# A change to a kernel

A Trainium2 kernel in raw Bass. Each change is traced through the code before it is run; then its result is given, and at the end why.

## The inputs

The reference program's inputs, by name, type and shape:

~~~text
x: float32 [1, 128, 256]
ctx_1024: float32 [1, 12544, 256]
mask_BxS2_bk1: bool [1, 12544]
mask_BxS2_ff1: float32 [1, 12544]
mask_BxSxS2_ik1: int32 [1, 128, 12544]
L0_xattn_w_kv: float32 [256, 2048]
L0_xattn_w_q: float32 [256, 1024]
L0_xattn_w_out1: float32 [1024, 256]
L0_xattn_w_out2: float32 [256, 256]
L0_xattn_gamma: float32 [256]
L0_attn_decay_logit: float32 []
L0_attn_out_scale: float32 []
L0_attn_q_scale: float32 [256]
L0_attn_k_scale: float32 [256]
L0_ffn_router_w: float32 [16, 256]
L0_ffn_router_bias: float32 [16]
L0_ffn_bank_mag: float32 [16, 256, 512]
L0_ffn_bank_freq: float32 [16, 256, 512]
L0_ffn_bank_phase: float32 [16, 512]
L0_ffn_bank_down: float32 [16, 512, 256]
L0_ffn_norm_w: float32 [256]
L1_xattn_Wq: float32 [256, 512]
L1_xattn_Wkv: float32 [256, 1024]
L1_xattn_Wo: float32 [512, 256]
L1_xattn_ln_x_g: float32 [256]
L1_xattn_ln_x_b: float32 [256]
L1_xattn_ln_l_g: float32 [256]
L1_xattn_ln_l_b: float32 [256]
L1_xattn_ln_o_g: float32 [256]
L1_xattn_ln_o_b: float32 [256]
L1_attn_ln_g: float32 [256]
L1_attn_ln_b: float32 [256]
L1_attn_mh_g: float32 [8, 64]
L1_attn_mh_b: float32 [8, 64]
L1_attn_W_up_l: float32 [512, 256]
L1_attn_b_up_l: float32 [512]
L1_attn_W_up_r: float32 [512, 256]
L1_attn_b_up_r: float32 [512]
L1_attn_W_down: float32 [256, 512]
L1_attn_b_down: float32 [256]
L1_attn_conv_w: float32 [4]
L1_attn_conv_b: float32 []
L1_attn_W_skip: float32 [512, 512]
L1_attn_b_skip: float32 [512]
L1_attn_W_i: float32 [8, 512]
L1_attn_b_i: float32 [8]
L1_attn_W_f: float32 [8, 512]
L1_attn_b_f: float32 [8]
L1_attn_W_o: float32 [512, 512]
L1_attn_b_o: float32 [512]
L1_attn_W_q: float32 [512, 512]
L1_attn_b_q: float32 [512]
L1_attn_W_k: float32 [512, 512]
L1_attn_b_k: float32 [512]
L1_attn_W_v: float32 [512, 512]
L1_attn_b_v: float32 [512]
L1_ffn_wr: float32 [256]
L1_ffn_br: float32 []
L1_ffn_W1: float32 [8, 256, 1024]
L1_ffn_b1: float32 [8, 1024]
L1_ffn_W2: float32 [8, 1024, 256]
L1_ffn_b2: float32 [8, 256]
L2_xattn_wq: float32 [256, 256]
L2_xattn_wk: float32 [256, 256]
L2_xattn_wv: float32 [256, 256]
L2_xattn_ln_gamma: float32 [256]
L2_xattn_ln_beta: float32 [256]
L2_xattn_dense_w: float32 [256, 256]
L2_xattn_dense_b: float32 [256]
L2_attn_W_qkv: float32 [256, 768]
L2_attn_W_o: float32 [256, 256]
L2_ffn_gate_w: float32 [8, 256]
L2_ffn_fc1_w: float32 [8, 1024, 256]
L2_ffn_fc1_b: float32 [8, 1, 1024]
L2_ffn_fc2_w: float32 [8, 1024, 256]
L2_ffn_fc2_b: float32 [8, 1, 256]
L3_attn_Wq: float32 [256, 256]
L3_attn_bq: float32 [256]
L3_attn_Wk: float32 [256, 256]
L3_attn_bk: float32 [256]
L3_attn_Wv: float32 [256, 256]
L3_attn_bv: float32 [256]
L3_attn_Wo: float32 [256, 256]
L3_attn_bo: float32 [256]
L3_ffn_g_info: float32 [12, 2, 256]
L3_ffn_W_qkv: float32 [256, 768]
L3_ffn_W_proj: float32 [256, 256]
L3_ffn_b_proj: float32 [256]
~~~

## The kernel

This version passes the check below. Parts that the changes do not touch are left out, as marked.

~~~python
from contextlib import ExitStack
import concourse.bass as bass
from concourse import mybir
ALU = mybir.AluOpType
ACT = mybir.ActivationFunctionType
AX = mybir.AxisListType
F32 = mybir.dt.float32
I32 = mybir.dt.int32
F32R = mybir.dt.float32r
T = 128
D = 256
DC = D // 128
# ... lines 13 to 36 left out
        self.used = self.banks = self.used_fast = 0
# ... lines 38 to 40 left out
        for sem in Stage.resting:
# ... lines 42 to 46 left out
    def sb(self, name, shape, dt=F32):
        n = 1
        for d in shape[1:]:
            n *= d
        if dt == F32R:
            assert self.used_fast + n <= self.fast, f"{self.name}: no room for {name}"
            v = self.fast_arena[0:shape[0], self.used_fast:self.used_fast + n]
            self.used_fast += n
        else:
            assert self.used + n <= self.arena_size, f"{self.name}: no room for {name}"
            v = self.arena[0:shape[0], self.used:self.used + n]
            self.used += n
            if dt != F32:
                v = v.bitcast(dt)
        names = "abcd"[:len(shape) - 1]
        if len(names) > 1:
            v = v.rearrange(f"p ({' '.join(names)}) -> p {' '.join(names)}", **dict(zip(names, shape[1:])))
        return v
    def ps(self, name, banks=1):
        at = self.banks
        self.banks += banks
        assert self.banks <= 8, f"{self.name}: no bank for {name}"
        return self.psum[:, at, :] if banks == 1 else self.psum[:, at:at + banks, :]
    def sem(self, name):
        if name not in self.sems:
            self.sems[name] = self.nc.alloc_semaphore(f"{self.name}_{name}")
        return self.sems[name]
# ... lines 74 to 85 left out
def linker(eng, sem, base=0):
    count = [0]
    def link(ins):
        count[0] += 1
        ins.then_inc(sem, 1)
        eng.wait_ge(sem, base + count[0])
    link.count = count
    return link
def dve_moments(dve, link, src, st, mv, eps, done, again=None):
# ... lines 95 to 113 left out
    link(dve.scalar_tensor_tensor(out=r, in0=half, scalar=1.5, in1=r, op0=ALU.add, op1=ALU.mult))
    dve.tensor_scalar(dst, src, mv[:, 0:1], r, ALU.subtract, ALU.mult).then_inc(done, 1)
    dve.wait_ge(done, 1)
class NormX:
    def __init__(self, s, x, ident, ps):
        self.s, self.x, self.ident, self.ps = s, x, ident, ps
        self.st, self.mv = s.sb("x_st", [128, 6]), s.sb("x_mv", [128, 4])
        self.xn, self.xnT = s.sb("xn", [128, D]), s.sb("xnT", [128, DC, T])
    def dve(self, dve, link):
        s = self.s
        dve_moments(dve, link, self.x[:, :], self.st[:, :], self.mv, 1e-5, s.sem("x_var"))
        dve_rescale(dve, link, self.xn[:, :], self.x[:, :], self.mv, s.sem("x_var"), s.sem("x_std"), s.sem("xn"))
        dve.wait_ge(s.sem("xnT_ps"), 1)
        dve.tensor_copy(self.xnT[:, :, :], self.ps[:, 0:D].rearrange("p (c t) -> p c t", c=DC)).then_inc(s.sem("xnT"), 1)
    def act(self, act):
        s = self.s
        act.wait_ge(s.sem("x_var"), 1)
        act.activation(self.mv[:, 2:3], self.mv[:, 1:2], ACT.Sqrt).then_inc(s.sem("x_std"), 1)
    def pe(self, pe):
        s = self.s
        pe.wait_ge(s.sem("xn"), 1)
        for c in range(DC):
            mm = pe.transpose(self.ps[:, c * 128:(c + 1) * 128], self.xn[:, c * 128:(c + 1) * 128], self.ident[:, :])
        mm.then_inc(s.sem("xnT_ps"), 1)
def cols(ps, c=DC):
    return ps[:, 0:c * 128].rearrange("p (c t) -> p c t", c=c)
def finish(eng, ins, sem, n=1):
    ins.then_inc(sem, 1)
    eng.wait_ge(sem, n)
def pe_transposes(pe, ps, src, ident, n=DC):
    for c in range(n):
        mm = pe.transpose(ps[:, c * 128:(c + 1) * 128], src[:, c * 128:(c + 1) * 128], ident[:, :])
    return mm
def pe_dense(pe, out, lhsT, rhs, n=DC):
    for c in range(n):
        mm = pe.matmul(out, lhsT(c), rhs(c), start=(c == 0), stop=(c == n - 1))
    return mm
# ... lines 151 to 156 left out
        self.A = A
        s.hand_on(A, "raw_in", "mean_in", "rstd_in", "wq_in", "wk_in", "wv_in")
    def sp(self, sp):
        A = self.A
        raw, mean, rstd, weights = first_parts(A)
        sp.dma_start(raw, A["ctxT"][:, :, 0:CH]).then_inc(A["sems"]["raw_in"], 16)
        for name, dst in (("mean", mean), ("rstd", rstd)):
            sp.dma_start(dst, A["ctx_" + name][0:CH].partition_broadcast(128)).then_inc(A["sems"][name + "_in"], 16)
        for name, dst in zip(("wq", "wk", "wv"), weights):
            sp.dma_start(dst, A["L1_xattn_" + name]).then_inc(A["sems"][name + "_in"], 16)
class ProjectedAttention:
    HD = 64
    RING = 8
    def __init__(self, s, H, A, prefix, ident, scale, keysT_dram, mask_dram=None, tail=None, parts_dram=None, side=None,
                 norm_dram=None, decay=None):
        self.s, self.H, self.A, self.prefix, self.ident, self.scale = s, H, A, prefix, ident, scale
        self.keysT_dram, self.mask_dram, self.tail, self.parts_dram = keysT_dram, mask_dram, tail, parts_dram
        self.side, self.norm_dram, self.decay = side, norm_dram, decay
        self.P, self.E = H // 2, H * self.HD
        self.N = NCH + (1 if tail is not None else 0)
        self.M = self.P * self.N
        E, P = self.E, self.P
# ... lines 179 to 199 left out
        self.outT, self.acc = s.sb("outT", [128, T]), s.sb("acc", [128, H, self.HD])
# ... lines 201 to 236 left out
        self.slot = {use: i % 2 for i, use in enumerate(uses)}
        self.before = {use: uses[i - 2] for i, use in enumerate(uses) if i >= 2}
# ... lines 239 to 261 left out
        for name, dst in (("wk", self.wk_raw), ("wq", self.wq_raw)):
            sp.dma_start(dst, self.A[self.prefix + name]).then_inc(self.s.sem(name + "_in"), 16)
# ... lines 264 to 293 left out
        for name, dst, src in (("mean", self.mean, self.norm_dram[0]), ("rstd", self.rstd, self.norm_dram[1])):
            sp.dma_start(dst[:, :], src[n * CH:(n + 1) * CH].partition_broadcast(128)).then_inc(self.s.sem(name + "_in"), 16)
# ... lines 296 to 303 left out
    def pe_queries(self, pe, nxT, nxT_sem, count=1):
# ... lines 305 to 329 left out
        ps = self.pe_slot(pe, "k", m, i)
# ... lines 331 to 334 left out
        lo, width = self.halves(n)[i]
# ... lines 336 to 349 left out
        ps = self.pe_slot(pe, *use)
# ... lines 351 to 367 left out
        for i, (lo, width) in enumerate(self.halves(n)):
# ... lines 369 to 418 left out
        pe.transpose(self.ps_o, self.outT[:, :], self.ident[:, :]).then_inc(s.sem("turn"), 1)
# ... lines 420 to 456 left out
        lo, width = self.halves(m // self.P)[i]
# ... lines 458 to 462 left out
        ps = self.ps_kv[self.slot[use]]
# ... lines 464 to 501 left out
        act.wait_ge(s.sem(name + "_in"), 16)
# ... lines 503 to 568 left out
        lo, width = self.halves(m // self.P)[i]
# ... lines 570 to 613 left out
        dve.wait_ge(s.sem("turn"), m + 1)
# ... lines 615 to 620 left out
                                     op0=ALU.mult, op1=ALU.add).then_inc(s.sem("acc"), 1)
# ... lines 622 to 650 left out
        dve.wait_ge(s.sem("acc"), 2 * self.M)
# ... lines 652 to 736 left out
        mm.then_inc(s.sem("out_ps"), 1)
# ... lines 738 to 746 left out
        self.s, self.A = s, A
# ... lines 748 to 756 left out
        self.total, self.beta = s.sb("side_total", [128, 2, 130]), s.sb("side_beta", [128, D])
# ... lines 758 to 771 left out
        s, A = self.s, self.A
        for dst, src in ((self.g, "L2_xattn_ln_gamma"), (self.b, "L2_xattn_ln_beta")):
# ... lines 774 to 829 left out
        link = linker(dve, s.sem("side_steps"), 14 * n)
# ... lines 831 to 846 left out
        link = linker(dve, s.sem("row_steps"))
# ... lines 848 to 922 left out
        self.s, self.A = s, A
# ... lines 924 to 975 left out
    for name, dst, src in rows:
        sp.dma_start(dst[:, :], A[src].partition_broadcast(128)).then_inc(s.sem(name + "_in"), 16)
# ... lines 978 to 981 left out
                       pattern=[[-1, 128]], channel_multiplier=1).then_inc(s.sem("ident"), 1)
    pool.wait_ge(s.sem("ident"), 1)
    hm = A["head_mask"]
    pool.memset(hm[:, :], 1.0).then_inc(s.sem("ones"), 1)
    pool.wait_ge(s.sem("ones"), 1)
# ... lines 987 to 996 left out
                       pattern=[[1, 128]], channel_multiplier=-1).then_inc(s.sem("causal"), 1)
    pool.iota(A["iota16"][:, :], [[1, 16]], base=0, channel_multiplier=0,
              allow_small_or_imprecise_dtypes=True).then_inc(s.sem("iota16"), 1)
    pool.memset(A["ones"][:, :], 1.0).then_inc(s.sem("ones3"), 1)
    pool.wait_ge(s.sem("causal"), 1)
    pool.wait_ge(s.sem("iota16"), 1)
    pool.wait_ge(s.sem("ones3"), 1)
def stage_l0_xattn(nc, A, x, ident):
    H = 16
# ... lines 1006 to 1013 left out
        nx, ny = NormX(s, x, ident, ps_a), RowNorm(s, "y", 1e-5)
# ... lines 1015 to 1031 left out
            pe.wait_ge(s.sem("ident"), 1)
            nx.pe(pe)
            pa.pe_queries(pe, nx.xnT, s.sem("xnT"))
# ... lines 1035 to 1066 left out
            dve.wait_ge(s.sem("out_ps"), 1)
# ... lines 1068 to 1075 left out
def stage_l1_xattn(nc, A, x, ident):
    H = 8
# ... lines 1078 to 1128 left out
            dve.wait_ge(s.sem("out_ps"), 1)
# ... lines 1130 to 1139 left out
        first = FirstExperts(s, A, "L2_ffn_", expert_buffers(A["ahead"]))
        wq, wd, g, b, bd, _, _ = small_weights(A)
# ... lines 1142 to 1147 left out
        nx, nq, ny = NormX(s, x, ident, ps_a), RowNorm(s, "nq", 1e-6), RowNorm(s, "ny", 1e-6)
# ... lines 1149 to 1162 left out
            pe.wait_ge(s.sem("xnT"), 1)
# ... lines 1164 to 1195 left out
                dve.wait_ge(s.sem(name + "_in"), 16)
# ... lines 1197 to 1218 left out
    sizes, places, at = (DC * D, DC * D, D, D, D, 3 * DC * D, DC * D), [], 0
# ... lines 1220 to 1222 left out
    wq, wd, g, b, bd, qkv, out = places
# ... lines 1224 to 1226 left out
        self.A = A
        s.hand_on(A, "wq_in", "wd_in", "g_in", "b_in", "bd_in", "w_qkv_in", "w_out_in")
    def sp(self, sp):
        A = self.A
        wq, wd, g, b, bd, qkv, out = small_weights(A)
        for name, dst, src in (("wq_in", wq, "L2_xattn_wq"), ("wd_in", wd, "L2_xattn_dense_w")):
            sp.dma_start(dst, A[src]).then_inc(A["sems"][name], 16)
        for name, dst, src in (("g_in", g, "L2_xattn_ln_gamma"), ("b_in", b, "L2_xattn_ln_beta"), ("bd_in", bd, "L2_xattn_dense_b")):
            sp.dma_start(dst, A[src].partition_broadcast(128)).then_inc(A["sems"][name], 16)
        for name, dst, src in (("w_qkv_in", qkv, "L2_attn_W_qkv"), ("w_out_in", out, "L2_attn_W_o")):
# ... lines 1237 to 1239 left out
        self.s, self.A = s, A
# ... lines 1241 to 1257 left out
def stage_l3_xattn(nc, A, x, ident):
    H, P, SEG, NS = 16, 8, 14, 7
    R = 8
    SEGS = [(0, 0, 2), (0, 2, 6), (0, 6, NCH)] + [(g, 0, NCH) for g in range(1, P)]
    size = [(c1 - c0) * CT // 2 for _, c0, c1 in SEGS]
    first = [sum(size[:i]) for i in range(len(SEGS) + 1)]
# ... lines 1264 to 1285 left out
        xn = flat("xn", D)
# ... lines 1287 to 1294 left out
        outT, acc = s.sb("outT", [128, T]), s.sb("acc", [128, H, 32])
# ... lines 1296 to 1395 left out
            def turn(i):
                b = slot["turn", i]
                wait_slot(pe, ("turn", i))
                pe.wait_ge(s.sem("outT"), i + 1)
                pe.transpose(ps_t[b][:, 0:T], outT[:, :], ident[:, :]).then_inc(s.sem("out_ps"), 1)
# ... lines 1401 to 1517 left out
            def turn(i):
                g, b, done = SEGS[i][0], slot["turn", i], sum(accs[:i])
                dve.wait_ge(s.sem("out_ps"), i + 1)
                mine = acc[:, 2 * g:2 * g + 2, :]
                parts = ps_t[b][:, 0:T].rearrange("p (h a e) -> p h a e", h=2, a=2)
                if accs[i] == 3:
                    dve.wait_ge(s.sem("alpha"), i)
                    dve.wait_ge(s.sem("acc"), done)
                    for a in range(2):
                        dve.scalar_tensor_tensor(out=acc[:, 2 * g + a, :], in0=acc[:, 2 * g + a, :], scalar=alpha[:, i - 1, a:a + 1],
                                                 in1=parts[:, 0, a, :], op0=ALU.mult, op1=ALU.add).then_inc(s.sem("acc"), 1)
                else:
                    dve.tensor_copy(mine, parts[:, 0, :, :]).then_inc(s.sem("acc"), 1)
                dve.wait_ge(s.sem("acc"), done + accs[i] - 1)
                dve.tensor_tensor(mine, mine, parts[:, 1, :, :], ALU.add).then_inc(s.sem("acc"), 1)
            def out(i):
                dve.wait_ge(s.sem("values"), first[i + 1])
                wait(dve, "out_ps", i)
                dve.tensor_copy(outT[:, :], ps_o[:, 0:T]).then_inc(s.sem("outT"), 1)
# ... lines 1537 to 1598 left out
class SmallHeads:
    H, HD = 16, 16
# ... lines 1601 to 1869 left out
def stage_l3_ffn(nc, A, x, ident):
    REG = 5
# ... lines 1872 to 2080 left out
class SlottedExperts:
    E, F, ROWS = 8, 1024, 32
# ... lines 2083 to 2103 left out
    def blocks(self, g):
        return range(4 * g, min(4 * g + 4, self.B))
# ... lines 2106 to 2133 left out
        def expert(b):
            return slice(b, b + 1) if b < self.E else bass.ds(spilled[b - self.E], 1)
# ... lines 2136 to 2145 left out
    def pool(self, pool):
        pool.iota(self.iota[:, :], [[1, self.B * self.ROWS]], base=1, channel_multiplier=0,
                  allow_small_or_imprecise_dtypes=True).then_inc(self.s.sem("slots"), 1)
# ... lines 2149 to 2166 left out
    def pe_turned(self, pe, g):
        s, R = self.s, self.rows(g)
# ... lines 2169 to 2189 left out
    def pe_back(self, pe):
        s = self.s
        pe.wait_ge(s.sem("gated"), 1)
        for g in range(self.G):
            R = self.rows(g)
            mm = pe.transpose(self.ps_k[0:R, g * T:(g + 1) * T], self.gated[:, g * T:g * T + R], self.ident[:, :])
        mm.then_inc(s.sem("back_ps"), 1)
    def pe_out(self, pe):
        s = self.s
        pe.wait_ge(s.sem("back"), self.G)
        for g in range(self.G):
            R = self.rows(g)
# ... lines 2202 to 2208 left out
    def act_group(self, act, g):
        s, R = self.s, self.rows(g)
# ... lines 2211 to 2216 left out
    def act_back(self, act):
        s = self.s
        act.wait_ge(s.sem("back_ps"), 1)
        for g in range(self.G):
            R = self.rows(g)
# ... lines 2222 to 2226 left out
    def dve_hidden(self, dve, g):
        s, R = self.s, self.rows(g)
# ... lines 2229 to 2235 left out
    def dve_down(self, dve, g):
        s, R = self.s, self.rows(g)
# ... lines 2238 to 2248 left out
def stage_l1_ffn(nc, A, x, ident):
    E, SPILL = 8, 3
    with Stage(nc, "l1f", held=HELD + SMALL) as s:
# ... lines 2252 to 2256 left out
        wr, br = s.sb("wr", [128, DC]), s.sb("br", [128, 1])
        key, fl, g8, q8, ab = (s.sb(n, [128, 1]) for n in ("key", "fl", "g8", "q8", "ab"))
        whole = s.sb("whole", [128, 1], I32)
        oh, mine, pl = s.sb("oh", [128, E]), s.sb("mine", [128, E]), s.sb("pl", [128, 1])
        fl32, z, slot = s.sb("fl32", [128, 1]), s.sb("z", [128, 1]), s.sb("slot", [128, 2])
        extra = s.sb("extra", [128, 4, 2 * E])
        over, past, tb = s.sb("over", [128, E]), s.sb("past", [128, SPILL, E]), s.sb("tb", [128, 1])
        count = s.sb("count", [128, SPILL])
        block = s.block()
        S = ex.static()
# ... lines 2267 to 2309 left out
        def _(dve):
# ... lines 2311 to 2336 left out
            upto = extra[:, 3, E:2 * E]
# ... lines 2338 to 2355 left out
def stage_l2_ffn(nc, A, x, ident):
    E = 8
    with Stage(nc, "l2f", held=HELD) as s:
# ... lines 2359 to 2364 left out
        sc, s2, oh = s.sb("sc", [128, E]), s.sb("s2", [128, E]), s.sb("oh", [128, 2, E])
        m, r = s.sb("m", [128, 2]), s.sb("r", [128, 4])
        ok, at, base, slot = s.sb("ok", [128, 2, E]), s.sb("at", [128, 2, E]), s.sb("base", [128, E]), s.sb("slot", [128, 2])
        other = s.sb("other", [128, E * ex.ROWS])
        block = s.block()
        S = ex.static()
# ... lines 2371 to 2375 left out
        def _(pe):
# ... lines 2377 to 2382 left out
            pe.matmul(ps_a[:, E:2 * E], A["ones"][:, :], oh[:, 0, :], start=False, stop=True,
                      skip_group_check=True).then_inc(s.sem("place_ps"), 1)
# ... lines 2385 to 2396 left out
        def _(act):
            nx.act(act)
            act.wait_ge(s.sem("shifted"), 1)
            act.activation(sc[:, :], sc[:, :], ACT.Exp, accum_out=r[:, 0:1]).then_inc(s.sem("exp"), 1)
# ... lines 2401 to 2408 left out
        def _(dve):
# ... lines 2410 to 2413 left out
            dve.tensor_scalar(sc[:, :], ps_k[:, 0:E], r[:, 1:2], None, ALU.subtract).then_inc(s.sem("shifted"), 1)
# ... lines 2415 to 2421 left out
            dve.sem_inc(s.sem("chosen"), 1)
# ... lines 2423 to 2425 left out
            dve.wait_ge(s.sem("place_ps"), 1)
            place = ps_a[:, 0:2 * E].rearrange("p (k e) -> p k e", k=2)
# ... lines 2428 to 2431 left out
            dve.wait_ge(s.sem("slots"), 1)
            link(dve.tensor_scalar(other[:, :], ex.iota[:, :], slot[:, 0:1], None, ALU.is_equal))
            finish(dve, dve.scalar_tensor_tensor(out=ex.disp[:, :], in0=ex.iota[:, :], scalar=slot[:, 1:2], in1=other[:, :],
                                                 op0=ALU.is_equal, op1=ALU.add), s.sem("disp"))
            link(dve.tensor_scalar(other[:, :], other[:, :], m[:, 0:1], None, ALU.mult))
            ex.dve_gathered(dve, 0, S, "xg")
            link(dve.tensor_scalar(ex.gated[:, :], ex.iota[:, :], slot[:, 1:2], m[:, 1:2], ALU.is_equal, ALU.mult))
            finish(dve, dve.tensor_tensor(ex.gated[:, :], ex.gated[:, :], other[:, :], ALU.add), s.sem("gated"))
            for g in range(2):
                ex.dve_hidden(dve, g)
                ex.dve_down(dve, g)
            ex.dve_out(dve, link)
def stage_l0_ffn(nc, A, x, ident):
    E, F = 16, 512
    FC = F // 128
    TWO_PI = 6.283185307179586
# ... lines 2448 to 2541 stand in the diff
                if n >= 2:
                    act.wait_ge(s.sem("y"), (n - 2) * 2 + 2)
                for j in range(2):
                    act.wait_ge(s.sem("freq_ps"), n * 2 + j + 1)
                    act.activation(pos[:, n % 2, j, :], ps_f[j][:, :], ACT.Relu).then_inc(s.sem("pos"), 1)
                for j in range(2):
                    act.wait_ge(s.sem("negabs"), n * 2 + j + 1)
                    act.activation(sp_[:, n % 2, j, :], sp_[:, n % 2, j, :], ACT.Exp).then_inc(s.sem("exp"), 1)
                if n >= 3:
                    act.wait_ge(s.sem("hid"), (n - 3) * 2 + 2)
                for j in range(2):
                    act.wait_ge(s.sem("mag_ps"), n * 2 + j + 1)
                    act.activation(mag[:, n % 3, j, :], ps_m[j][:, :], ACT.Tanh).then_inc(s.sem("tanh"), 1)
# ... lines 2555 to 2563 stand in the diff
                for j in range(2):
                    act.wait_ge(s.sem("angle"), n * 2 + j + 1)
                    act.activation(arg[:, j, :], arg[:, j, :], ACT.Sin, bias=quarter[:, 0:1]).then_inc(s.sem("cos"), 1)
                if n + 2 < PAIRS:
                    soft(n + 2)
            act.wait_ge(s.sem("ms"), 1)
            act.activation(r[:, 1:2], r[:, 2:3], ACT.Sqrt).then_inc(s.sem("rms"), 1)
        @block.vector
        def _(dve):
            def fold(n):
                k = n % 2
                for j in range(2):
                    dve.wait_ge(s.sem("pos"), n * 2 + j + 1)
                    dve.scalar_tensor_tensor(out=sp_[:, k, j, :], in0=pos[:, k, j, :], scalar=-2.0,
                                             in1=ps_f[j][:, :], op0=ALU.mult, op1=ALU.add).then_inc(s.sem("negabs"), 1)
            def turned(n):
                k = n % 2
                dve.wait_ge(s.sem("log"), n + 1)
# ... lines 2582 to 2660 stand in the diff
            dve.wait_ge(s.sem("rms"), 1)
            dve_rsqrt(dve, link, r[:, 0:1], r[:, 1:2], r[:, 2:3])
            dve.wait_ge(s.sem("nw_in"), 16)
            link(dve.scalar_tensor_tensor(out=acc[:, :], in0=acc[:, :], scalar=r[:, 0:1], in1=nw[:, :],
                                          op0=ALU.mult, op1=ALU.mult))
            link(dve.tensor_tensor(x[:, :], x[:, :], acc[:, :], ALU.add))
def stage_l1_attn(nc, A, x, ident):
    H, HD, I = 8, 64, 512
    IC = I // 128
# ... lines 2670 to 2672 left out
    with Stage(nc, "mls", held=AHEAD + BUFFER) as s:
        first = FirstExperts(s, A, "L1_ffn_", expert_buffers(A["ahead"]) + expert_buffers(A["experts0"]))
# ... lines 2675 to 2683 left out
        xa, xaT, base = s.sb("xa", [128, D]), s.sb("xaT", [128, DC, T]), s.sb("base", [128, D])
# ... lines 2685 to 2697 left out
        den, hh, sq, hn = s.sb("den", [128, H]), s.sb("hh", [128, I]), s.sb("sq", [128, I]), s.sb("hn", [128, I])
# ... lines 2699 to 2703 left out
        def _(sp):
            def row(n, done):
                sp.dma_start(rows[n][:, :], A[PFX + n].partition_broadcast(128)).then_inc(s.sem(done), 16)
# ... lines 2707 to 2716 left out
            for n in ("q", "k", "o"):
                sp.dma_start(wts[n][:, :, :], A[PFX + "W_" + n]).then_inc(s.sem(f"w_{n}_in"), 16)
# ... lines 2719 to 2736 left out
        def _(pe):
# ... lines 2738 to 2779 left out
            for c in range(IC):
                for odd in range(2):
                    lo = HD * odd
# ... lines 2783 to 2837 left out
        def _(dve):
# ... lines 2839 to 2865 left out
            for m in range(1, K):
                ins = dve.scalar_tensor_tensor(out=xh[:, :], in0=xt[:, m:m + I], scalar=rows["conv_w"][:, m:m + 1],
# ... lines 2868 to 2898 left out
            for c in range(IC):
                ins = dve.tensor_scalar(qT[:, c, :], P[0][:, c * T:(c + 1) * T], bqk[:, 0, c:c + 1], None, ALU.add)
            ins.then_inc(s.sem("qT"), 1)
            dve.wait_ge(s.sem("k_ps"), 1)
            for c in range(IC):
                ins = dve.tensor_scalar(kT[:, c, :], P[1][:, c * T:(c + 1) * T], bqk[:, 1, c:c + 1], HD ** -0.5,
# ... lines 2905 to 2926 left out
            for g in range(2):
# ... lines 2928 to 2939 left out
                finish(dve, dve.tensor_tensor(h3, h3, add_cols(hmu[:, gs], HD), ALU.subtract), s.sem("centered"), g + 1)
            for g in range(2):
                gs, half = slice(4 * g, 4 * g + 4), slice(256 * g, 256 * g + 256)
                dve.wait_ge(s.sem("sq"), g + 1)
# ... lines 2944 to 2956 left out
def more_layouts(i, out):
# ... lines 2958 to 2987 left out
    out["L3_ffn_W_kqv"] = chunked(np.concatenate([w[:, D:2 * D], w[:, :D], w[:, 2 * D:]], 1))
    out["L3_ffn_guide"] = i["L3_ffn_g_info"][0, 0]
    out["L3_ffn_W_proj"] = chunked(i["L3_ffn_W_proj"])
    out["L3_ffn_b_proj"] = i["L3_ffn_b_proj"]
    for p, w1, b1, w2, b2 in (("L1_ffn_", i["L1_ffn_W1"], i["L1_ffn_b1"], i["L1_ffn_W2"], i["L1_ffn_b2"]),
                              ("L2_ffn_", i["L2_ffn_fc1_w"].transpose(0, 2, 1), i["L2_ffn_fc1_b"][:, 0],
                               i["L2_ffn_fc2_w"], i["L2_ffn_fc2_b"][:, 0])):
        out[p + "W1"] = np.stack([chunked(w) for w in w1])
        out[p + "W2"] = np.stack([chunked(w) for w in w2])
        out[p + "b1"] = b1
        out[p + "b2"] = b2
    out["L1_ffn_wr"] = i["L1_ffn_wr"].reshape(DC, 128).T
# ... lines 3000 to 3006 stand in the diff
        out["L0_ffn_bank_" + n] = np.stack([chunked(w) for w in i["L0_ffn_bank_" + n]])
    p = "L1_attn_"
    out[p + "W_up"] = chunked(np.concatenate([i[p + "W_up_l"].T, i[p + "W_up_r"].T], 1))
    for n in ("skip", "q", "k", "v", "o", "down"):
        out[p + "W_" + n] = chunked(i[p + "W_" + n].T)
    out[p + "W_if"] = chunked(np.concatenate([i[p + "W_i"].T, i[p + "W_f"].T], 1))
    for n in ("b_up_l", "b_up_r", "b_skip", "b_v", "b_o", "mh_g", "mh_b", "b_down", "conv_w", "conv_b"):
        out[p + n] = i[p + n].reshape(-1)
    out[p + "ln_cols"] = np.stack([i[p + "ln_g"].reshape(DC, 128).T, i[p + "ln_b"].reshape(DC, 128).T], 1)
    out[p + "b_qk"] = np.stack([i[p + "b_q"].reshape(-1, 128).T, i[p + "b_k"].reshape(-1, 128).T], 1)
    out[p + "b_if"] = np.stack([i[p + "b_i"], i[p + "b_f"]], 1)
def stage_store(nc, A, x, ident):
    with Stage(nc, "store") as s:
# ... lines 3020 to 3026 left out
def program(nc, A, stages):
    Stage.resting = []
    with ExitStack() as ctx:
# ... lines 3030 to 3032 left out
        A["causal"] = ctx.enter_context(nc.sbuf_tensor("causal", [128, 128], F32))
        A["iota16"] = ctx.enter_context(nc.sbuf_tensor("iota16", [128, 16], F32))
        A["ones"] = ctx.enter_context(nc.sbuf_tensor("ones", [128, 128], F32))
# ... lines 3036 to 3043 left out
        for stage in [*stages, stage_store]:
            if stage is stage_l0_ffn:
                A["soon"], A["sems"] = soon.enter_context(nc.sbuf_tensor("soon", [128, SOON], F32)), {}
            if stage is stage_l1_attn:
                soon.close()
                ahead_at = -(-nc.sbuf_base // 32) * 32
                A["ahead"], A["sems"] = held.enter_context(nc.sbuf_tensor("ahead", [128, AHEAD], F32)), {}
                experts_at = -(-nc.sbuf_base // 32) * 32
                A["experts0"] = held.enter_context(nc.sbuf_tensor("experts0", [128, BUFFER], F32))
# ... lines 3053 to 3098 left out
~~~

## The check

Each version is built for the chip and then run in the instruction-level simulator with its race detector on. The run must end, and the outputs must be finite and agree with the reference within bounds. A version can fail by a data race, a semaphore race, a deadlock, NaN or inf, wrong values, a read of memory that it has not written, or a refusal by the build. The simulator fills memory that was never written with NaN and refuses most reads of bytes that still belong to an earlier tile.

## Change 1, to the kernel above

~~~diff
--- before.py
+++ after.py
@@ -2448,94 +2448,156 @@
     C1 = 6.28125
     C2 = TWO_PI - C1
     LOW, HIGH = -4.712387, 1.570796
-    PAIRS = E // 2
+    ROWS, SPILL, RING = 64, 3, 6
+    B, S = E + SPILL, E * ROWS
+    G = -(-B // 2)
+    PAIRS, ALL = G // 2, B * ROWS
+    PIECES = [(0, 512), (512, S), (S, ALL)]
     with Stage(nc, "l0f", held=SOON) as s:
         soon = FirstParts(s, A)
-        wm, wf = s.sb("wm", [128, 2, 2, DC, F]), s.sb("wf", [128, 2, 2, DC, F])
-        wd = s.sb("wd", [128, 2, 2, FC, D])
-        ph = s.sb("ph", [128, E, FC])
+        wm, wf = s.sb("wm", [128, RING, DC, F]), s.sb("wf", [128, RING, DC, F])
+        wd = s.sb("wd", [128, RING, FC, D])
+        ph = s.sb("ph", [128, RING // 2, F])
         wr, br = s.sb("wr", [128, DC, E]), s.sb("br", [128, E])
         nw = s.sb("nw", [128, D])
-        sc, oh = s.sb("sc", [128, E]), s.sb("oh", [128, 2, E])
-        m, r, gate = s.sb("m", [128, 2]), s.sb("r", [128, 4]), s.sb("gate", [128, E])
+        sc, oh, both = s.sb("sc", [128, E]), s.sb("oh", [128, 2, E]), s.sb("both", [128, E])
+        m, r = s.sb("m", [128, 2]), s.sb("r", [128, 4])
+        ok, at = s.sb("ok", [128, 2, E]), s.sb("at", [128, 2, E])
+        base, slot = s.sb("base", [128, E]), s.sb("slot", [128, 2, 2])
+        extra, past = s.sb("extra", [128, 5, 2 * E]), s.sb("past", [128, SPILL, E])
+        count, spilled = s.sb("count", [128, SPILL]), s.sb("spilled", [128, SPILL], I32)
+        front = s.sb("front", [128, S + 3 * ALL])
+        iota, first, disp, gated = (front[:, 0:S], front[:, S:S + ALL], front[:, S + ALL:S + 2 * ALL], front[:, S + 2 * ALL:S + 3 * ALL])
+        y = front[:, 0:G * D].rearrange("p (g d) -> p g d", g=G)
+        hidT = front[:, G * D:G * D + 2 * F].rearrange("p (j f t) -> p j f t", j=2, f=FC)
+        xg, back = s.sb("xg", [128, DC, ALL]), s.sb("back", [128, G, T])
         sp_, pos, mag = s.sb("sp", [128, 2, 2, F]), s.sb("pos", [128, 2, 2, F]), s.sb("mag", [128, 3, 2, F])
-        turns, arg = s.sb("turns", [128, 2, F]), s.sb("arg", [128, 2, F])
+        arg = s.sb("arg", [128, 2, F])
         whole = s.sb("whole", [128, 2, F], I32)
         quarter = s.sb("quarter", [128, 1])
-        hid = s.sb("hid", [128, 2, 2, FC, T])
+        hid = s.sb("hid", [128, 2, 2, F])
         acc, sq = s.sb("acc", [128, D]), s.sb("sq", [128, D])
-        ps_m, ps_f = [s.ps(f"ps_m{j}") for j in range(2)], [s.ps(f"ps_f{j}") for j in range(2)]
-        ps_t, ps_y = s.ps("ps_t"), [s.ps(f"ps_y{j}") for j in range(2)]
-        nx = NormX(s, x, ident, ps_t)
+        ps_m, ps_f, ps_t, ps_y = ([s.ps(f"ps_{k}{j}") for j in range(2)] for k in "mfty")
+        ps_x = [ps_m, ps_f, ps_t]
+        ps_out = ps_y[0][:, D:2 * D]
+        nx = NormX(s, x, ident, ps_t[0])
         block = s.block()
+        def blocks(g):
+            return range(2 * g, min(2 * g + 2, B))
+        def used(b):
+            return (b - RING) // 2 + 1
         @block.sync
         def _(sp):
             load_rows(sp, s, A, [("br", br, "L0_ffn_router_bias")])
             sp.dma_start(wr[:, :, :], A["L0_ffn_router_w"]).then_inc(s.sem("wr_in"), 16)
-            for n in range(PAIRS):
-                b = n % 2
-                for name, dst, used in (("freq", wf, "freq_ps"), ("mag", wm, "mag_ps")):
-                    for j in range(2):
-                        if n >= 2:
-                            sp.wait_ge(s.sem(used), (n - 2) * 2 + j + 1)
-                        sp.dma_start(dst[:, b, j, :, :], A["L0_ffn_bank_" + name][2 * n + j:2 * n + j + 1, :, :, :]).then_inc(
-                            s.sem(f"{name}_in{b}{j}"), 16)
-                if n == 0:
-                    sp.dma_start(ph[:, :, :], A["L0_ffn_bank_phase"]).then_inc(s.sem("phase_in"), 16)
+            for b in range(B):
+                if b == E:
+                    sp.wait_ge(s.sem("spilled"), 1)
+                    more = [sp.value_load(spilled[0:1, j:j + 1], min_val=0, max_val=E - 1) for j in range(SPILL)]
+                e = slice(b, b + 1) if b < E else bass.ds(more[b - E], 1)
+                for name, dst, done in (("freq", wf, "freq_ps"), ("mag", wm, "mag_ps")):
+                    if b >= RING:
+                        sp.wait_ge(s.sem(done), used(b))
+                    sp.dma_start(dst[:, b % RING, :, :], A["L0_ffn_bank_" + name][e, :, :, :]).then_inc(s.sem(f"{name}_in{b % RING}"), 16)
+                if b >= RING:
+                    sp.wait_ge(s.sem("y"), used(b))
+                sp.dma_start(ph[ROWS * (b % 2):ROWS * (b % 2 + 1), b // 2 % (RING // 2), :],
+                             A["L0_ffn_bank_phase"][e, :].to_broadcast([ROWS, F])).then_inc(s.sem(f"phase_in{b % RING}"), 16)
             load_rows(sp, s, A, [("nw", nw, "L0_ffn_norm_w")])
             soon.sp(sp)
         @block.gpsimd
         def _(pool):
-            for n in range(PAIRS):
-                b = n % 2
-                for j in range(2):
-                    e = 2 * n + j
-                    if n >= 2:
-                        pool.wait_ge(s.sem("expert_ps"), (n - 2) * 2 + j + 1)
-                    pool.dma_start(wd[:, b, j, :, :], A["L0_ffn_bank_down"][e:e + 1, :, :, :]).then_inc(
-                        s.sem(f"down_in{b}{j}"), 16)
+            pool.iota(iota, [[1, S]], base=1, channel_multiplier=0, allow_small_or_imprecise_dtypes=True).then_inc(s.sem("slots"), 1)
+            for b in range(B):
+                if b == E:
+                    pool.wait_ge(s.sem("spilled"), 1)
+                    more = [pool.value_load(spilled[0:1, j:j + 1], min_val=0, max_val=E - 1) for j in range(SPILL)]
+                e = slice(b, b + 1) if b < E else bass.ds(more[b - E], 1)
+                if b >= RING:
+                    pool.wait_ge(s.sem("expert_ps"), used(b))
+                pool.dma_start(wd[:, b % RING, :, :], A["L0_ffn_bank_down"][e, :, :, :]).then_inc(s.sem(f"down_in{b % RING}"), 16)
         @block.tensor
         def _(pe):
             nx.pe(pe)
             pe.wait_ge(s.sem("wr_in"), 16)
             pe.wait_ge(s.sem("xnT"), 1)
             pe_dense(pe, ps_y[0][:, 0:E], lambda c: nx.xnT[:, c, :], lambda c: wr[:, c, :]).then_inc(s.sem("router_ps"), 1)
+            pe.wait_ge(s.sem("chosen"), 1)
+            pe.matmul(ps_y[1][:, 0:E], A["causal"][:, :], both[:, :], start=True, stop=True)
+            pe.matmul(ps_y[1][:, E:2 * E], A["ones"][:, :], both[:, :], start=True, stop=True).then_inc(s.sem("place_ps"), 1)
+            for i, (lo, hi) in enumerate(PIECES):
+                pe.wait_ge(s.sem("disp"), i + 1)
+                for c in range(DC):
+                    pe.matmul(ps_x[i][c][:, 0:hi - lo], nx.xn[:, c * 128:(c + 1) * 128], disp[:, lo:hi],
+                              start=True, stop=True).then_inc(s.sem(f"xg_ps{c}"), 1)
             def up(n):
-                b = n % 2
+                for name, ps, w, free in (("freq", ps_f, wf, "negabs"), ("mag", ps_m, wm, "tanh")):
+                    for j in range(2):
+                        g = 2 * n + j
+                        if n >= 1:
+                            pe.wait_ge(s.sem(free), (n - 1) * 2 + j + 1)
+                        for c in range(DC):
+                            for b in blocks(g):
+                                if c == 0:
+                                    pe.wait_ge(s.sem(f"{name}_in{b % RING}"), b // RING * 16 + 16)
+                                k = ROWS * (b % 2)
+                                mm = pe.matmul(ps[j][k:k + ROWS, :], xg[:, c, b * ROWS:(b + 1) * ROWS], w[:, b % RING, c, :],
+                                               start=(c == 0), stop=(c == DC - 1))
+                        mm.then_inc(s.sem(name + "_ps"), 1)
+            def turn(n):
                 for j in range(2):
-                    pe.wait_ge(s.sem(f"freq_in{b}{j}"), n // 2 * 16 + 16)
+                    pe.wait_ge(s.sem("hid"), n * 2 + j + 1)
                     if n >= 1:
-                        pe.wait_ge(s.sem("negabs"), (n - 1) * 2 + j + 1)
+                        pe.wait_ge(s.sem("hidT"), (n - 1) * 2 + j + 1)
                     for f in range(FC):
-                        mm = pe_dense(pe, ps_f[j][:, f * T:(f + 1) * T], lambda c: wf[:, b, j, c, f * 128:(f + 1) * 128],
-                                      lambda c: nx.xnT[:, c, :])
-                    mm.then_inc(s.sem("freq_ps"), 1)
+                        mm = pe.transpose(ps_t[j][:, f * T:(f + 1) * T], hid[:, n % 2, j, f * 128:(f + 1) * 128], ident[:, :])
+                    mm.then_inc(s.sem("hidT_ps"), 1)
+            def down(n):
                 for j in range(2):
-                    pe.wait_ge(s.sem(f"mag_in{b}{j}"), n // 2 * 16 + 16)
+                    g = 2 * n + j
+                    pe.wait_ge(s.sem("hidT"), g + 1)
                     if n >= 1:
-                        pe.wait_ge(s.sem("tanh"), (n - 1) * 2 + j + 1)
+                        pe.wait_ge(s.sem("y_in"), (n - 1) * 2 + j + 1)
                     for f in range(FC):
-                        mm = pe_dense(pe, ps_m[j][:, f * T:(f + 1) * T], lambda c: wm[:, b, j, c, f * 128:(f + 1) * 128],
-                                      lambda c: nx.xnT[:, c, :])
-                    mm.then_inc(s.sem("mag_ps"), 1)
-            def down(n):
-                b = n % 2
-                for j in range(2):
-                    pe.wait_ge(s.sem(f"down_in{b}{j}"), n // 2 * 16 + 16)
-                    if n >= 1:
-                        pe.wait_ge(s.sem("acc"), (n - 1) * 2 + j + 1)
-                    else:
-                        pe.wait_ge(s.sem("router"), 1)
-                    pe.wait_ge(s.sem("hid"), n * 2 + j + 1)
-                    pe_dense(pe, ps_y[j][:, 0:D], lambda c: hid[:, b, j, c, :], lambda c: wd[:, b, j, c, :], FC).then_inc(s.sem("expert_ps"), 1)
+                        for b in blocks(g):
+                            if f == 0:
+                                pe.wait_ge(s.sem(f"down_in{b % RING}"), b // RING * 16 + 16)
+                            k = ROWS * (b % 2)
+                            mm = pe.matmul(ps_y[j][k:k + ROWS, 0:D], hidT[:, j, f, k:k + ROWS], wd[:, b % RING, f, :],
+                                           start=(f == 0), stop=(f == FC - 1))
+                    mm.then_inc(s.sem("expert_ps"), 1)
+            def out(n):
+                for g in (2 * n, 2 * n + 1):
+                    R = ROWS * len(blocks(g))
+                    pe.wait_ge(s.sem("y_in"), 2 * n + 2)
+                    mm = pe.matmul(ps_out, back[0:R, g, :], y[0:R, g, :], start=(g == 0), stop=(g == G - 1), skip_group_check=True)
+                if n == PAIRS - 1:
+                    mm.then_inc(s.sem("out_ps"), 1)
+            for c in range(DC):
+                pe.wait_ge(s.sem(f"xg{c}"), 2)
             up(0)
+            for c in range(DC):
+                pe.wait_ge(s.sem(f"xg{c}"), 3)
+            pe.wait_ge(s.sem("gated"), 1)
+            for g in range(G):
+                R, ps = ROWS * len(blocks(g)), (ps_t[0], ps_t[1], ps_y[1])[g // 4]
+                mm = pe.transpose(ps[0:R, g % 4 * T:(g % 4 + 1) * T], gated[:, g * T:g * T + R], ident[:, :])
+                if g % 4 == 3 or g == G - 1:
+                    mm.then_inc(s.sem("back_ps"), 1)
             up(1)
+            pe.wait_ge(s.sem("back"), 4)
             for n in range(PAIRS):
                 if n + 2 < PAIRS:
                     up(n + 2)
+                if n >= 2:
+                    out(n - 2)
                 if n >= 1:
+                    turn(n - 1)
                     down(n - 1)
+            out(PAIRS - 2)
+            turn(PAIRS - 1)
             down(PAIRS - 1)
+            out(PAIRS - 1)
         @block.scalar
         def _(act):
             def soft(n):
@@ -2555,9 +2617,12 @@
                 act.wait_ge(s.sem("exp"), n * 2 + 2)
                 act.activation(sp_[:, n % 2, :, :], sp_[:, n % 2, :, :], ACT.Ln, bias=A["ones"][:, 0:1]).then_inc(s.sem("log"), 1)
             nx.act(act)
-            soft(0)
             act.wait_ge(s.sem("second"), 1)
             act.activation(r[:, 1:2], r[:, 0:1], ACT.Exp).then_inc(s.sem("ratio"), 1)
+            for i, (lo, hi) in enumerate(PIECES):
+                act.wait_ge(s.sem("xg_ps1"), i + 1)
+                act.activation(xg[:, 1, lo:hi], ps_x[i][1][:, 0:hi - lo], ACT.Copy).then_inc(s.sem("xg1"), 1)
+            soft(0)
             soft(1)
             act.wait_ge(s.sem("quarter"), 1)
             for n in range(PAIRS):
@@ -2582,79 +2647,128 @@
                 if n >= 1:
                     dve.wait_ge(s.sem("hid"), n * 2)
                 for j in range(2):
-                    for f in range(FC):
-                        at = slice(f * T, (f + 1) * T)
-                        ins = dve.scalar_tensor_tensor(out=arg[:, j, at], in0=sp_[:, k, j, at], scalar=ph[:, 2 * n + j, f:f + 1],
-                                                       in1=pos[:, k, j, at], op0=ALU.add, op1=ALU.add)
-                    ins.then_inc(s.sem("y"), 1)
+                    dve.scalar_tensor_tensor(out=arg[:, j, :], in0=sp_[:, k, j, :], scalar=0.1, in1=pos[:, k, j, :],
+                                             op0=ALU.add, op1=ALU.add).then_inc(s.sem("sum"), 1)
+                for j in range(2):
+                    for b in blocks(2 * n + j):
+                        dve.wait_ge(s.sem(f"phase_in{b % RING}"), b // RING * 16 + 16)
+                    dve.wait_ge(s.sem("sum"), n * 2 + j + 1)
+                    dve.tensor_tensor(arg[:, j, :], arg[:, j, :], ph[:, (2 * n + j) % (RING // 2), :], ALU.add).then_inc(s.sem("y"), 1)
                 for j in range(2):
                     dve.wait_ge(s.sem("y"), n * 2 + j + 1)
-                    dve.tensor_scalar(turns[:, j, :], arg[:, j, :], 1 / TWO_PI, 0.25, ALU.mult, ALU.add).then_inc(s.sem("turns"), 1)
-                for j in range(2):
-                    dve.wait_ge(s.sem("turns"), n * 2 + j + 1)
-                    dve.tensor_copy(whole[:, j, :], turns[:, j, :]).then_inc(s.sem("whole"), 1)
+                    dve.tensor_scalar(whole[:, j, :], arg[:, j, :], 1 / TWO_PI, 0.25, ALU.mult, ALU.add).then_inc(s.sem("whole"), 1)
                 for j in range(2):
                     dve.wait_ge(s.sem("whole"), n * 2 + j + 1)
-                    dve.tensor_copy(turns[:, j, :], whole[:, j, :]).then_inc(s.sem("k"), 1)
-                for j in range(2):
-                    dve.wait_ge(s.sem("k"), n * 2 + j + 1)
-                    dve.scalar_tensor_tensor(out=arg[:, j, :], in0=turns[:, j, :], scalar=-C1, in1=arg[:, j, :],
+                    dve.scalar_tensor_tensor(out=arg[:, j, :], in0=whole[:, j, :], scalar=-C1, in1=arg[:, j, :],
                                              op0=ALU.mult, op1=ALU.add).then_inc(s.sem("less_c1"), 1)
                 for j in range(2):
                     dve.wait_ge(s.sem("less_c1"), n * 2 + j + 1)
-                    dve.scalar_tensor_tensor(out=arg[:, j, :], in0=turns[:, j, :], scalar=-C2, in1=arg[:, j, :],
+                    dve.scalar_tensor_tensor(out=arg[:, j, :], in0=whole[:, j, :], scalar=-C2, in1=arg[:, j, :],
                                              op0=ALU.mult, op1=ALU.add).then_inc(s.sem("less_c2"), 1)
                 for j in range(2):
                     dve.wait_ge(s.sem("less_c2"), n * 2 + j + 1)
                     dve.tensor_scalar(arg[:, j, :], arg[:, j, :], HIGH, LOW, ALU.min, ALU.max).then_inc(s.sem("angle"), 1)
-            def add(n):
+            def turn(n):
                 for j in range(2):
-                    e = n * 2 + j
-                    dve.wait_ge(s.sem("expert_ps"), e + 1)
-                    if e >= 1:
-                        dve.wait_ge(s.sem("acc"), e)
-                    dve.scalar_tensor_tensor(out=acc[:, :], in0=ps_y[j][:, 0:D], scalar=gate[:, e:e + 1],
-                                             in1=acc[:, :], op0=ALU.mult, op1=ALU.add).then_inc(s.sem("acc"), 1)
+                    dve.wait_ge(s.sem("hidT_ps"), n * 2 + j + 1)
+                    if n >= 1:
+                        dve.wait_ge(s.sem("expert_ps"), (n - 1) * 2 + j + 1)
+                    dve.tensor_copy(hidT[:, j, :, :], cols(ps_t[j], FC)).then_inc(s.sem("hidT"), 1)
+            def store(n):
+                for j in range(2):
+                    g = n * 2 + j
+                    dve.wait_ge(s.sem("expert_ps"), g + 1)
+                    dve.tensor_copy(y[:, g, :], ps_y[j][:, 0:D]).then_inc(s.sem("y_in"), 1)
             link = linker(dve, s.sem("dve_steps"))
             nx.dve(dve, link)
             finish(dve, dve.memset(quarter[:, :], TWO_PI / 4), s.sem("quarter"))
-            fold(0)
+            link(dve.memset(extra[:, :, :], 0.0))
+            link(dve.tensor_scalar(base[:, :], A["iota16"][:, 0:E], float(ROWS), None, ALU.mult))
             dve.wait_ge(s.sem("br_in"), 16)
             dve.wait_ge(s.sem("router_ps"), 1)
-            finish(dve, dve.tensor_tensor(sc[:, :], ps_y[0][:, 0:E], br[:, :], ALU.add), s.sem("router"))
+            link(dve.tensor_tensor(sc[:, :], ps_y[0][:, 0:E], br[:, :], ALU.add))
             dve_first_max(dve, link, A, sc[:, :], E, m[:, 0:1], r[:, 3:4], oh[:, 0, :])
             link(dve.scalar_tensor_tensor(out=sc[:, :], in0=oh[:, 0, :], scalar=FAR, in1=sc[:, :], op0=ALU.mult, op1=ALU.add))
             dve_first_max(dve, link, A, sc[:, :], E, m[:, 1:2], r[:, 3:4], oh[:, 1, :])
+            finish(dve, dve.tensor_tensor(both[:, :], oh[:, 0, :], oh[:, 1, :], ALU.add), s.sem("chosen"))
             dve.tensor_tensor(r[:, 0:1], m[:, 1:2], m[:, 0:1], ALU.subtract).then_inc(s.sem("second"), 1)
-            link(dve.memset(acc[:, :], 0.0))
-            dve.wait_ge(s.sem("phase_in"), 16)
-            finish(dve, dve.tensor_scalar(ph[:, :, :], ph[:, :, :], 0.1, None, ALU.add), s.sem("phase"))
+            def distribute(i, place, lower):
+                here = place.unsqueeze(1).to_broadcast([128, 2, E])
+                link(dve.tensor_tensor(at[:, :, :], here, lower.unsqueeze(1).to_broadcast([128, 2, E]), ALU.add))
+                link(dve.tensor_tensor(ok[:, :, :], ok[:, :, :], oh[:, :, :], ALU.mult))
+                link(dve.tensor_tensor(at[:, :, :], at[:, :, :], ok[:, :, :], ALU.mult))
+                link(dve.tensor_reduce(slot[:, i, :], at[:, :, :], AX.X, ALU.add))
+            def dispatch(piece, i):
+                lo, hi = PIECES[piece]
+                names = iota[:, lo:hi] if i == 0 else iota[:, 0:hi - lo]
+                link(dve.tensor_scalar(first[:, lo:hi], names, slot[:, i, 0:1], None, ALU.is_equal))
+                dve.scalar_tensor_tensor(out=disp[:, lo:hi], in0=names, scalar=slot[:, i, 1:2], in1=first[:, lo:hi],
+                                         op0=ALU.is_equal, op1=ALU.add).then_inc(s.sem("disp"), 1)
+            def gathered(i):
+                lo, hi = PIECES[i]
+                dve.wait_ge(s.sem("xg_ps0"), i + 1)
+                dve.tensor_copy(xg[:, 0, lo:hi], ps_x[i][0][:, 0:hi - lo]).then_inc(s.sem("xg0"), 1)
+            dve.wait_ge(s.sem("place_ps"), 1)
+            place, total = sq[:, 0:E], ps_y[1][:, E:2 * E]
+            link(dve.tensor_copy(place, ps_y[1][:, 0:E]))
+            link(dve.tensor_scalar(ok[:, :, :], place.unsqueeze(1).to_broadcast([128, 2, E]), ROWS + 0.5, None, ALU.is_lt))
+            distribute(0, place, base[:, :])
+            dve.wait_ge(s.sem("slots"), 1)
+            dispatch(0, 0)
+            dispatch(1, 0)
+            gathered(0)
+            link(dve.tensor_scalar(extra[:, 0, E:2 * E], total, ROWS + 0.5, None, ALU.is_gt))
+            for i in range(4):
+                link(dve.tensor_tensor(extra[:, i + 1, E:2 * E], extra[:, i, E:2 * E], extra[:, i, E - 2 ** i:2 * E - 2 ** i], ALU.add))
+            upto = extra[:, 4, E:2 * E]
+            link(dve.tensor_tensor(base[:, :], upto, extra[:, 0, E:2 * E], ALU.subtract))
+            link(dve.tensor_scalar(base[:, :], base[:, :], float(ROWS), float(-ROWS), ALU.mult, ALU.add))
+            link(dve.tensor_scalar(ok[:, :, :], place.unsqueeze(1).to_broadcast([128, 2, E]), ROWS + 0.5, None, ALU.is_gt))
+            distribute(1, place, base[:, :])
+            dispatch(2, 1)
+            gathered(1)
+            dve.wait_ge(s.sem("ratio"), 1)
+            link(dve.tensor_scalar(r[:, 2:3], r[:, 1:2], 1.0, None, ALU.add))
+            link(dve.reciprocal(r[:, 2:3], r[:, 2:3]))
+            link(dve.tensor_tensor(r[:, 3:4], r[:, 1:2], r[:, 2:3], ALU.mult))
+            gathered(2)
+            for i, (lo, hi) in enumerate(((0, S), (S, ALL))):
+                names = iota[:, 0:hi - lo]
+                link(dve.tensor_scalar(gated[:, lo:hi], names, slot[:, i, 1:2], r[:, 3:4], ALU.is_equal, ALU.mult))
+            finish(dve, dve.scalar_tensor_tensor(out=gated[:, :], in0=first[:, :], scalar=r[:, 2:3], in1=gated[:, :],
+                                                 op0=ALU.mult, op1=ALU.add), s.sem("gated"))
+            link(dve.tensor_tensor(past[:, :, :], upto.unsqueeze(1).to_broadcast([128, SPILL, E]),
+                                   A["iota16"][:, 0:SPILL].unsqueeze(2).to_broadcast([128, SPILL, E]), ALU.is_le))
+            link(dve.tensor_reduce(count[:, :], past[:, :, :], AX.X, ALU.add))
+            finish(dve, dve.tensor_scalar(spilled[:, :], count[:, :], E - 1.0, None, ALU.min), s.sem("spilled"))
+            fold(0)
+            for i, ps in enumerate((ps_t[0], ps_t[1])):
+                dve.wait_ge(s.sem("back_ps"), i + 1)
+                dve.tensor_copy(back[:, 4 * i:4 * i + 4, :], cols(ps, 4)).then_inc(s.sem("back"), 1)
+            dve.wait_ge(s.sem("back_ps"), 3)
+            dve.tensor_copy(back[:, 8, :], ps_y[1][:, 0:T]).then_inc(s.sem("back"), 1)
+            dve.tensor_copy(back[0:ROWS, 9, :], ps_y[1][0:ROWS, T:2 * T]).then_inc(s.sem("back"), 1)
             fold(1)
             for n in range(PAIRS):
                 k = n % 2
                 turned(n)
-                if n == 0:
-                    dve.wait_ge(s.sem("ratio"), 1)
-                    link(dve.tensor_scalar(r[:, 2:3], r[:, 1:2], 1.0, None, ALU.add))
-                    link(dve.reciprocal(r[:, 2:3], r[:, 2:3]))
-                    link(dve.tensor_tensor(r[:, 3:4], r[:, 1:2], r[:, 2:3], ALU.mult))
-                    link(dve.tensor_scalar(gate[:, :], oh[:, 0, :], r[:, 2:3], None, ALU.mult))
-                    link(dve.scalar_tensor_tensor(out=gate[:, :], in0=oh[:, 1, :], scalar=r[:, 3:4], in1=gate[:, :],
-                                                  op0=ALU.mult, op1=ALU.add))
                 if n + 2 < PAIRS:
                     fold(n + 2)
                 if n >= 1:
-                    add(n - 1)
+                    turn(n - 1)
                 for j in range(2):
                     dve.wait_ge(s.sem("cos"), n * 2 + j + 1)
                     dve.wait_ge(s.sem("tanh"), n * 2 + j + 1)
                     if n >= 2:
-                        dve.wait_ge(s.sem("expert_ps"), (n - 2) * 2 + 2)
-                    dve.tensor_tensor(hid[:, k, j, :, :], mag[:, n % 3, j, :].rearrange("p (f t) -> p f t", f=FC),
-                                      arg[:, j, :].rearrange("p (f t) -> p f t", f=FC), ALU.mult).then_inc(s.sem("hid"), 1)
-            add(PAIRS - 1)
-            dve.wait_ge(s.sem("acc"), E)
+                        dve.wait_ge(s.sem("hidT_ps"), (n - 2) * 2 + 2)
+                    dve.tensor_tensor(hid[:, k, j, :], mag[:, n % 3, j, :], arg[:, j, :], ALU.mult).then_inc(s.sem("hid"), 1)
+                if n >= 1:
+                    store(n - 1)
+            turn(PAIRS - 1)
+            store(PAIRS - 1)
+            dve.wait_ge(s.sem("out_ps"), 1)
             link = linker(dve, s.sem("dve_end"))
+            link(dve.tensor_copy(acc[:, :], ps_out))
             link(dve.tensor_tensor(sq[:, :], acc[:, :], acc[:, :], ALU.mult))
             link(dve.tensor_reduce(r[:, 2:3], sq[:, :], AX.X, ALU.add))
             dve.tensor_scalar(r[:, 2:3], r[:, 2:3], 1 / D, 1e-6, ALU.mult, ALU.add).then_inc(s.sem("ms"), 1)
@@ -3000,7 +3114,7 @@
     out["L1_ffn_br"] = i["L1_ffn_br"].reshape(1)
     out["L2_ffn_gate_w"] = chunked(i["L2_ffn_gate_w"].T)
     out["L0_ffn_router_w"] = chunked(i["L0_ffn_router_w"].T)
-    out["L0_ffn_bank_phase"] = np.ascontiguousarray(i["L0_ffn_bank_phase"].reshape(16, 4, 128).transpose(2, 0, 1))
+    out["L0_ffn_bank_phase"] = i["L0_ffn_bank_phase"]
     for n in ("router_bias", "norm_w"):
         out["L0_ffn_" + n] = i["L0_ffn_" + n]
     for n in ("mag", "freq", "down"):
~~~

### Trace

1. The hunks, in order.
 - Constants: E=16, ROWS=64, SPILL=3, RING=6, so B=19, S=1024, G=10, PAIRS=5, ALL=1216 and PIECES of 512, 512 and 192 columns.
 - Buffers: `wm`, `wf`, `wd` become rings of 6 blocks and `ph` a ring of 3 groups. `front` overlays `iota`, `first`, `disp`, `gated` with `y` and `hidT`. `xg`, `back` and the small routing tiles are new; `turns` and `gate` go.
 - PSUM: eight banks, m, f, t, y by two. `ps_out` is the upper half of `ps_y[0]`.
 - sync: one loop over 19 blocks, loading freq, mag and phase, with waits on `freq_ps`, `mag_ps`, `y` and `spilled`.
 - gpsimd: `iota` and the `wd` ring, with waits on `expert_ps` and `spilled`.
 - tensor: place, gather, `up`, `turn`, `down`, `out`, and transposes of `gated`.
 - scalar: `soft(0)` moves behind the ratio and the xg copies.
 - vector: routing, dispatch, `turned` with phase waits, `turn`, `store`.
 - layout: the phase bank is left as [16, 512].

2. Space. The printed tiles are: weights 3×6144=18432 floats, `ph` 1536, `front` 4672, `xg` 2432, `back` 1280, `sp`/`pos`/`mag` 7168, `arg` and `whole` 2048, `hid` 2048, `acc` and `sq` 512, NormX 522, and about 670 small ones. The sum is about 41320 floats, or 161 KiB. SOON is defined in lines left out, so the total cannot be formed. The Trainium skill's page "SBUF — State Buffer" gives about 208 KiB usable, which leaves some 46 KiB for SOON and the held tiles. PSUM is exactly 8 banks, which `assert self.banks <= 8` allows.

3. The `front` overlay. `iota` is 0:1024, `first` 1024:2240, `disp` 2240:3456, `gated` 3456:4672. `y` is 0:2560 and `hidT` 2560:3584. Could `hidT` overwrite `disp` or `gated` while PE reads them? The first `hidT` write is in `turn(0)`, after DVE waited `back_ps` 3, which follows the transposes of `gated`; the matmuls that read `disp` come earlier on PE. The Trainium skill's page "TensorE: Matmul & The Clock Gate" states that matmuls complete in program order. Closed.

4. Gather. `disp` increments are 1, 2, 3 for the pieces, and PE waits `i + 1`. The outputs go to `ps_m`, `ps_f`, `ps_t`. `up(0)` overwrites `ps_f` and `ps_m`, and waits `xg0` and `xg1` at 2, so both copies are done. The transposes into `ps_t` wait for 3, and those into `ps_y[1]` follow `gated`, which DVE signals after its last read of `total`. Closed. `extra` shifts by 1, 2, 4, 8 into columns E-8 and up, all zeroed by the memset. Closed.

5. The ring on the sync queue. `used(b) = (b - RING) // 2 + 1`. For b=0..5 there is no wait: three loads each. For b=6 the order is:
 - `wait_ge(freq_ps, 1)`, load freq into slot 0;
 - `wait_ge(mag_ps, 1)`, load mag into slot 0;
 - `wait_ge(s.sem("y"), used(b))` with used(6)=1, then the phase load.
 Only then comes b=7. The waits sit on one sync program, so nothing of block 7 is issued before `y` reaches 1.

6. Who raises `y` to 1? The printed increments stand in `turned`: `... ph[:, (2 * n + j) % (RING // 2), :], ALU.add).then_inc(s.sem("y"), 1)`. The first is in `turned(0)`. The DVE program is `fold(0)`, the `back` copies, `fold(1)`, then the loop that opens with `turned(0)`. So `y` ≥ 1 needs `fold(1)` to have passed its waits.

7. What does `fold(1)` need? `dve.wait_ge(s.sem("pos"), n * 2 + j + 1)` gives 3 and 4. `pos` comes from ACT's `soft(1)`, which waits `freq_ps` at `n * 2 + j + 1`, that is 3 and 4. `freq_ps` 4 is the last matmul of `up(1)` for j=1.

8. What does `up(1)` need? n=1, j=1 gives g=3 and `blocks(3)` = 6, 7. At c=0 PE waits `freq_in0` ≥ 6//6*16+16 = 32 and `freq_in1` ≥ 7//6*16+16 = 32. `freq_in1` has 16 from block 1; the second 16 is block 7's freq load, which step 5 shows behind `y` ≥ 1.

9. Is there another way out? Could `freq_ps` reach 4 by other increments? It is raised once per j in `up` only: 2 after `up(0)`, 3 after g=2 (blocks 4 and 5, both preloaded), and the fourth needs block 7. Could ACT reach `pos` 4 otherwise? `soft(1)` is the only source, and it precedes the main ACT loop. Could DVE reach `turned(0)` first? No, `fold(1)` is before the `for n in range(PAIRS)` loop. The gpsimd queue feeds only `wd`. The cycle is closed: SP waits for `y` 1, DVE for `pos` 4, ACT for `freq_ps` 4, PE for `freq_in1` 32, which SP would issue. It depends on no timing and no data.

10. Was the old code free of this? It loaded phases once at n=0 with no `y` wait on sync, and pair 1 lay in its own buffer. The new ring of 6 blocks holds one and a half pairs while the prologue runs two pairs ahead; the `y` wait for the phase is what blocks, since the freq and mag waits for blocks 6 and 7 are already met by `up(0)` at 1 (`mag_ps` 1 needs no `tanh` at n=0).

11. `spilled` and pool. DVE raises `spilled` before `fold(0)`, so those waits hold nothing up. For wd, b=6 waits `expert_ps` 1, and the `down(0)` that raises it needs blocks 0..3 only. No second cycle there.

12. Accumulation in `ps_out`. It shares the bank of `ps_y[0]`. `out(0)` starts the sum, then `down(1)` issues `start=(f == 0)` into columns 0:256 for both 64-row halves. The Trainium skill's page "PSUM — Partial Sum Buffer" says such a start clears the written bits of the whole 2 KiB bank over the quadrants touched. `out(1)`, with start false, would then overwrite the columns 256:512, and only the last pair's groups 8 and 9 would survive. This is a real wrong-values fault, met only if execution gets that far.

13. Half group 9. `blocks(9)` is block 18 only; rows 64..127 of the PSUM banks hold group 7's finite values, and `out` reads `y[0:64]`. `ph` rows 64..127 of slot 0 hold block 13. No unwritten read there.

14. Weighing. The deadlock of steps 5 to 9 is certain on every schedule and comes in the prologue, before any `out`. The PSUM overwrite of step 12 would give wrong values later and is not reached. A refusal at build over an unseen rule or over SOON is the remaining alternative. The forecast is a hang, with SP stopped at block 6's phase wait and PE waiting for block 7's freq weights.

Verdict before the run: it deadlocks (chance of passing: 2 in 100).

### Result

The version deadlocked.

~~~text
DeadlockException: Deadlock detected!
simulate(): machine quiescent with 28 timeline(s) still parked — deadlock:
  core 0 I-23170: parked on SemWait { wait: SyncWait { sync_type: semaphore, id: 247, ant_name: Some("l0f_y"), wait_mode: sem_ge_imm, wait_value: Some(1), wait_reg: None }, receive_overhead_ns: 0 }
  core 0 I-23312: parked on SemWait { wait: SyncWait { sync_type: semaphore, id: 101, ant_name: Some("l0f_expert_ps"), wait_mode: sem_ge_imm, wait_value: Some(1), wait_reg: None }, receive_overhead_ns: 8 }
  core 0 I-23448: parked on SemWait { wait: SyncWait { sync_type: semaphore, id: 230, ant_name: Some("l0f_freq_in1"), wait_mode: sem_ge_imm, wait_value: Some(32), wait_reg: None }, receive_overhead_ns: 29 }
  core 0 I-23764: parked on SemWait { wait: SyncWait { sync_type: semaphore, id: 245, ant_name: Some("l0f_freq_ps"), wait_mode: sem_ge_imm, wait_value: Some(4), wait_reg: None }, receive_overhead_ns: 8 }
[cut]
~~~

## Trying a fix

Steps 5 to 9 found it: I-23170 is sync on `l0f_y` 1, I-23448 is PE on `l0f_freq_in1` 32; the message is cut. A repair must issue both blocks' weights before their group's phase wait. Step 12's overwritten `ps_out` needs its chain kept unbroken by `down`.

~~~diff
--- before.py
+++ after.py
@@ -2500,8 +2500,11 @@
                         sp.wait_ge(s.sem(done), used(b))
                     sp.dma_start(dst[:, b % RING, :, :], A["L0_ffn_bank_" + name][e, :, :, :]).then_inc(s.sem(f"{name}_in{b % RING}"), 16)
-                if b >= RING:
-                    sp.wait_ge(s.sem("y"), used(b))
-                sp.dma_start(ph[ROWS * (b % 2):ROWS * (b % 2 + 1), b // 2 % (RING // 2), :],
-                             A["L0_ffn_bank_phase"][e, :].to_broadcast([ROWS, F])).then_inc(s.sem(f"phase_in{b % RING}"), 16)
+                if b % 2 == 1 or b == B - 1:
+                    for a in blocks(b // 2):
+                        e = slice(a, a + 1) if a < E else bass.ds(more[a - E], 1)
+                        if a >= RING:
+                            sp.wait_ge(s.sem("y"), used(a))
+                        sp.dma_start(ph[ROWS * (a % 2):ROWS * (a % 2 + 1), a // 2 % (RING // 2), :],
+                                     A["L0_ffn_bank_phase"][e, :].to_broadcast([ROWS, F])).then_inc(s.sem(f"phase_in{a % RING}"), 16)
             load_rows(sp, s, A, [("nw", nw, "L0_ffn_norm_w")])
             soon.sp(sp)
@@ -2570,5 +2573,5 @@
                 for g in (2 * n, 2 * n + 1):
                     R = ROWS * len(blocks(g))
-                    pe.wait_ge(s.sem("y_in"), 2 * n + 2)
+                    pe.wait_ge(s.sem("y_in"), G)
                     mm = pe.matmul(ps_out, back[0:R, g, :], y[0:R, g, :], start=(g == 0), stop=(g == G - 1), skip_group_check=True)
                 if n == PAIRS - 1:
@@ -2590,13 +2593,11 @@
                 if n + 2 < PAIRS:
                     up(n + 2)
-                if n >= 2:
-                    out(n - 2)
                 if n >= 1:
                     turn(n - 1)
                     down(n - 1)
-            out(PAIRS - 2)
             turn(PAIRS - 1)
             down(PAIRS - 1)
-            out(PAIRS - 1)
+            for n in range(PAIRS):
+                out(n)
         @block.scalar
         def _(act):
~~~

Each phase wait now follows all weights that `turned` for the slot's previous group depends on; groups 3, 5, 7 and 9 trace through without a cycle. `y` keeps all ten groups, so `out` can run after the last `down`, and `y_in` reaches `G` in `store(4)` before PE writes that bank. No space is added. Left-out helpers, or a later race that the hang hid, remain the risk; the counts favour a pass. Chance of passing: 80 in 100.

The patched version passed the check.

The pass confirms that the cycle is gone; the patched version was not run on a chip. Both blocks' weights now precede their group's phase loads. The cause's "must issue both blocks' weights" is too strong: a `ph` with ten group slots would need no `y` wait, and another queue could carry the phases, if their waits close no cycle there. Moving every `out` behind the last `down` gives up their interleaving with `turn` and `down`; no run tested that hunk alone.

## Why change 1 failed

The deciding rule comes from the code: one engine's program passes its waits in order, and no semaphore here has another producer. Before the change the phases were loaded once, at n=0, into a `ph` that was never reused, so that load needed no wait. A chip would hang too, since the cycle depends on neither timing nor data.

The trace in hindsight. The forecast was right. Step 8 decided it, with steps 5 to 7 as the other links. Step 9 says "The gpsimd queue feeds only `wd`"; it also runs `pool.iota` and raises `slots`, which leaves the cycle unchanged. Step 11 says that `down(0)` "needs blocks 0..3 only". That holds for `wd` alone: on PE `down(0)` stands behind `up(2)` and `up(3)`, so it also needs the freq and mag weights of blocks up to 15. In the failed version the pool wait on `expert_ps` 1 therefore hangs behind the same cycle, as I-23312 shows, but it is not a link of it. Step 2 could not form its total because SOON is in left-out lines; the program reached the simulator, so space did not stop the build.

Step 12's second fault was never reached in a run. By the code, the patched version does not have it: every `out` follows the last `down`, so no later start clears the bank of `ps_y[0]` while the sum is open.

To carry over. When a load that waits for a late consumer joins an in-order queue with ring loads, check that no block needed to reach that consumer sits behind the wait, above all where the prologue runs further ahead than the ring holds.
